# A change to a kernel

A Trainium2 kernel in Tile. Each change is traced through the code before it is run; then its result is given, and at the end why.

## The inputs

From the reference program:

~~~python
kernel_name = 'mk_sandwich_d1_jaxref_r4_62c996'
~~~

The reference program's inputs, by name, type and shape:

~~~text
L0_attn_video: float32 [8, 512, 256]
L0_attn_Wq: float32 [256, 256]
L0_attn_bq: float32 [256]
L0_attn_Wk: float32 [256, 256]
L0_attn_bk: float32 [256]
L0_attn_Wv: float32 [256, 256]
L0_attn_bv: float32 [256]
L0_attn_Wo: float32 [256, 256]
L0_attn_bo: float32 [256]
L0_attn_proj: float32 [64, 16]
L0_attn_W1: float32 [1024, 256]
L0_attn_b1: float32 [1024]
L0_attn_W2: float32 [256, 1024]
L0_attn_b2: float32 [256]
L0_attn_g2: float32 [256]
L0_attn_be2: float32 [256]
L0_attn_g3: float32 [256]
L0_attn_be3: float32 [256]
L0_ffn_gate_w: float32 [8, 256]
L0_ffn_ln_w: float32 [256]
L0_ffn_ln_b: float32 [256]
L0_ffn_fc1s: float32 [8, 1024, 256]
L0_ffn_b1s: float32 [8, 1024]
L0_ffn_fc2s: float32 [8, 256, 1024]
L0_ffn_b2s: float32 [8, 256]
~~~

## The kernel

This version passes the check below. Parts that the changes do not touch are left out, as marked.

~~~python
from contextlib import ExitStack
import concourse.bass as bass
import concourse.tile as tile
from concourse import bass_isa, mybir
from concourse.bass import ts
from concourse.masks import make_identity
from concourse._compat import with_exitstack
F32 = mybir.dt.float32
BF = mybir.dt.bfloat16
I32 = mybir.dt.int32
AF = mybir.ActivationFunctionType
ALU = mybir.AluOpType
AX = mybir.AxisListType
PSUM = bass.MemoryType.PSUM
# ... lines 15 to 18 left out
def performer_moe_kernel(
# ... lines 20 to 30 left out
    cols: bass.AP,
# ... lines 32 to 36 left out
):
    nc = tc.nc
    P = 128
    T, D = x_in.shape
    NB, NT = 8, 4
    NC = T // P
    TB = NT * P
    KD = D // P
    H, DH, M = 16, 16, 64
    HC = H // KD
    FF = w1.shape[1]
    NF = FF // P
    E = gw.shape[1]
    CAP = T // E
    NJ = CAP // P
    XG = D + E + 1
    NORM = DH ** -0.25
    RATIO = M ** -0.5
    EPS_K = 1e-4
    LN_EPS = 1e-5
    const = ctx.enter_context(tc.tile_pool(name="const", bufs=1))
# ... lines 58 to 72 stand in the diff
    nc.gpsimd.iota(mod_i, pattern=[[-1, P]], base=P, channel_multiplier=1)
    nc.vector.tensor_scalar(mod_i, mod_i, E - 1, None, ALU.bitwise_and)
    same = sp.tile([P, P], BF, name="same")
    nc.vector.tensor_scalar(same, mod_i, 0.0, None, ALU.is_equal)
    before = sp.tile([P, P], BF, name="before")
    nc.gpsimd.affine_select(
        out=before, in_=same, compare_op=ALU.is_gt, fill=0.0,
        base=0, pattern=[[1, P]], channel_multiplier=-1,
    )
    ones_w = sp.tile([P, 2 * P], BF, name="ones_w")
    nc.gpsimd.memset(ones_w, 1.0)
    one_c = sp.tile([P, 1], F32, name="one_c")
    nc.gpsimd.memset(one_c, 1.0)
    pcol = sp.tile([P, 1], F32, name="pcol")
    nc.gpsimd.iota(
        pcol, pattern=[[0, 1]], base=0, channel_multiplier=1,
        allow_small_or_imprecise_dtypes=True,
    )
    ccol = sp.tile([P, NC, NJ], BF, name="ccol")
    nc.gpsimd.iota(
# ... lines 93 to 98 stand in the diff
        allow_small_or_imprecise_dtypes=True,
    )
    def row(i):
        return rows_sb[:, i, :]
    def row_n(i, n):
        return rows_sb[:, i : i + 1, :].to_broadcast([P, n, D])
    def ln_stats(src, n, tag):
        st = small.tile([P, n, 6], F32, tag="st", name=f"st_{tag}")
# ... lines 107 to 113 stand in the diff
        return mv, rs
    def plain(dst, src, mv, rs, i):
        nc.vector.tensor_scalar(
            dst, src, mv[:, i, 0:1], rs[:, i : i + 1], ALU.subtract, ALU.mult
        )
    def affine(dst, src, mv, rs, i, gi, bi):
        nc.vector.scalar_tensor_tensor(
            dst, src, mv[:, i, 0:1], row(gi), ALU.subtract, ALU.mult
# ... lines 122 to 127 stand in the diff
        for i in range(n):
            plain(dst[:, i, :], src[:, i, :], mv, rs, i)
        return mv, rs
    def ln_affine(dst, src, n, gi, bi, tag):
        mv, rs = ln_stats(src, n, tag)
        for i in range(n):
            affine(dst[:, i, :], src[:, i, :], mv, rs, i, gi, bi)
    def transposed(pool, dst, src, tag):
        for c in range(KD):
            pt = pool.tile([P, TB], F32, tag="mm", name=f"pt_{tag}_{c}")
            for t in range(NT):
                nc.tensor.transpose(pt[:, ts(t, P)], src[:, t, ts(c, P)], ident)
            nc.scalar.copy(dst[:, c, :], pt)
    with ExitStack() as attn:
        ps_px = attn.enter_context(tc.tile_pool(name="ps_px", bufs=2, space=PSUM))
        ps_mm = attn.enter_context(tc.tile_pool(name="ps_mm", bufs=3, space=PSUM))
        ps_sm = attn.enter_context(tc.tile_pool(name="ps_sm", bufs=1, space=PSUM))
        wp = attn.enter_context(tc.tile_pool(name="w", bufs=1))
        a2 = attn.enter_context(tc.tile_pool(name="a2", bufs=2))
        a1 = attn.enter_context(tc.tile_pool(name="a1", bufs=1))
        x0s = {}
        def load_x(b):
            x0 = a2.tile([P, NT, D], F32, tag="x0", name=f"x0_{b}", bufs=4)
            nc.sync.dma_start(
                x0, x_in[b * TB : (b + 1) * TB, :].rearrange("(t p) d -> p t d", p=P)
            )
            x0s[b] = x0
        wq_sb = wp.tile([P, KD, D], F32, name="wq_sb")
        wk_sb = wp.tile([P, KD, D], F32, name="wk_sb")
        wv_sb = wp.tile([P, KD, D], F32, name="wv_sb")
        wo_sb = wp.tile([P, KD, D], F32, name="wo_sb")
        w1_sb = wp.tile([P, KD, FF], F32, name="w1_sb")
        w2_sb = wp.tile([P, NF, D], F32, name="w2_sb")
        gw_sb = wp.tile([P, KD, E], F32, name="gw_sb")
        pj = wp.tile([P, HC, M], F32, name="pj")
        nc.gpsimd.memset(pj, 0.0)
        nc.sync.dma_start(wk_sb, wk.rearrange("(c p) o -> p c o", p=P))
        nc.sync.dma_start(wq_sb, wq.rearrange("(c p) o -> p c o", p=P))
        nc.scalar.dma_start(cols_sb, cols)
        for h in range(HC):
            nc.scalar.dma_start(pj[h * DH : (h + 1) * DH, h, :], projT)
        nc.vector.tensor_scalar(pj, pj, NORM, None, ALU.mult)
        nc.sync.dma_start(wv_sb, wv.rearrange("(c p) o -> p c o", p=P))
# ... lines 171 to 178 left out
        hsel = wp.tile([P, HC], F32, name="hsel")
        nc.gpsimd.memset(hsel, 0.5 * NORM * NORM)
        nc.gpsimd.affine_select(
            out=hsel, in_=hsel, compare_op=ALU.is_ge, fill=0.0,
            base=0, pattern=[[-DH, HC]], channel_multiplier=1,
        )
        nc.gpsimd.affine_select(
            out=hsel, in_=hsel, compare_op=ALU.is_ge, fill=0.0,
            base=DH - 1, pattern=[[DH, HC]], channel_multiplier=-1,
        )
        v_augs, ctxs = [], []
        for i in range(2):
            va = wp.tile([P, NT, H, DH + 1], F32, name=f"v_aug{i}")
            nc.gpsimd.memset(va, 1.0)
            v_augs.append(va)
            cb = wp.tile([P, H // 2, 2, DH + 1], F32, name=f"ctxb{i}")
            nc.gpsimd.memset(cb, 0.0)
            ctxs.append(cb)
        def project(b, xnT, w_sb, col, tag):
            qT = a1.tile([P, KD, TB], F32, tag=f"{tag}T", name=f"{tag}T_{b}")
            sq = a1.tile([P, KD, TB], F32, tag="sq", name=f"sq{tag}_{b}")
            for c in range(KD):
                pq = ps_mm.tile([P, TB], F32, tag="mm", name=f"p{tag}_{b}_{c}")
                for kc in range(KD):
                    nc.tensor.matmul(
                        pq, w_sb[:, kc, ts(c, P)], xnT[:, kc, :],
                        start=(kc == 0), stop=(kc == KD - 1),
                    )
                nc.vector.tensor_scalar(
                    qT[:, c, :], pq, cols_sb[:, col + c : col + c + 1], None, ALU.add
                )
                nc.scalar.activation(sq[:, c, :], qT[:, c, :], AF.Square)
            pd = ps_sm.tile([P, NT, H], F32, tag="sm", name=f"pd{tag}_{b}")
            for t in range(NT):
                for c in range(KD):
                    nc.tensor.matmul(
                        pd[:, t, c * HC : (c + 1) * HC], sq[:, c, ts(t, P)], hsel,
                        start=True, stop=True,
                    )
            diag = small.tile([P, NT, H], F32, tag=f"diag{tag}", name=f"diag{tag}_{b}", bufs=2)
# ... lines 219 to 225 left out
        def raw_features(qT, t, tag):
            pxs = ps_px.tile([P, 2, KD, HG, M], F32, tag="px", name=tag)
            for c in range(KD):
                for g in range(2):
                    gs = slice(g * 64, (g + 1) * 64)
                    nc.tensor.matmul(
                        pxs[:, g, c, :, :].rearrange("p h m -> p (h m)"),
                        qT[gs, c, ts(t, P)],
# ... lines 234 to 237 left out
        xns, r1s, hTs = {}, {}, {}
        def normalise(b):
            load_x(b)
            xn = a2.tile([P, NT, D], F32, tag="xn", name=f"xn_{b}")
            ln_plain(xn, x0s[b], NT, f"a{b}")
            xns[b] = xn
        def attention(b):
            v_aug, ctxb = v_augs[b % 2], ctxs[b % 2]
            xn = xns.pop(b)
            xnT = a1.tile([P, KD, TB], F32, tag="xnT", name=f"xnT_{b}")
            transposed(ps_mm, xnT, xn, f"x{b}")
            nc.gpsimd.tensor_tensor(xn, xn, row_n(BO, NT), ALU.add)
# ... lines 250 to 254 left out
            kp = a1.tile([P, NT, H, M], F32, tag="kp", name=f"kp_{b}")
            mxk = small.tile([P, NT, H], F32, tag="mxk", name=f"mxk_{b}", bufs=2)
            for t in range(NT):
                pxs = raw_features(kT, t, f"pxk_{b}_{t}")
                for g in range(2):
                    nc.vector.tensor_reduce(
                        head_cols(mxk[:, t, :], g), pxs[:, g, :, :, :], AX.X, ALU.max
# ... lines 262 to 268 left out
            mxt = small.tile([P, H], F32, tag="mxt", name=f"mxt_{b}", bufs=2)
            nc.vector.tensor_reduce(mxt, mxk.rearrange("p t h -> p h t"), AX.X, ALU.max)
            mxa = small.tile([P, H], F32, tag="mxa", name=f"mxa_{b}", bufs=2)
            nc.gpsimd.partition_all_reduce(mxa, mxt, P, bass_isa.ReduceOp.max)
            nstab = small.tile([P, H], F32, tag="nstab", name=f"nstab_{b}", bufs=2)
            nc.vector.tensor_scalar(nstab, mxa, -1.0, None, ALU.mult)
            for t in range(NT):
                pv = ps_mm.tile([P, D], F32, tag="mm", name=f"pv_{b}_{t}")
                for kc in range(KD):
                    nc.tensor.matmul(
                        pv, xnT[:, kc, ts(t, P)], wv_sb[:, kc, :],
                        start=(kc == 0), stop=(kc == KD - 1),
                    )
                nc.vector.tensor_tensor(
# ... lines 283 to 285 left out
                    ALU.add,
# ... lines 287 to 289 left out
            def contexts(pairs):
                for hp in pairs:
                    for h in (2 * hp, 2 * hp + 1):
                        nc.scalar.activation(
                            kp[:, :, h, :], kp[:, :, h, :], AF.Exp, bias=nstab[:, h : h + 1]
# ... lines 295 to 308 left out
            r1 = a2.tile([P, NT, D], F32, tag="r1", name=f"r1_{b}", bufs=3)
            r1s[b] = r1
            qds, qpTs, ats = {}, {}, {}
            def features(t):
                qd = a2.tile([P, H, M], F32, tag="qd", name=f"qd_{b}_{t}")
                pxs = raw_features(qT, t, f"pxq_{b}_{t}")
                for g in range(2):
                    sh = small.tile([P, KD, HG], F32, tag="sh", name=f"sh_{b}_{t}_{g}")
                    nc.vector.tensor_reduce(sh, pxs[:, g, :, :, :], AX.X, ALU.max)
                    nc.vector.tensor_tensor(sh, sh, head_cols(diagq[:, t, :], g), ALU.add)
# ... lines 319 to 325 left out
            def turned(t):
                qd = qds.pop(t)
                qpT = a2.tile([P, H // 2, P], F32, tag="qpT", name=f"qpT_{b}_{t}")
                for g in range(2):
                    pt = ps_mm.tile([P, 4, P], F32, tag="mm", name=f"ptq_{b}_{t}_{g}")
                    for i in range(4):
                        hp = 4 * g + i
                        nc.tensor.transpose(
                            pt[:, i, :],
                            qd[:, 2 * hp : 2 * hp + 2, :].rearrange("p h m -> p (h m)"),
                            ident,
                        )
                    nc.scalar.activation(
                        qpT[:, 4 * g : 4 * g + 4, :], pt, AF.Copy,
                        bias=RATIO * EPS_K, scale=RATIO,
                    )
                qpTs[t] = qpT
            def read(t):
                qpT = qpTs.pop(t)
                po = ps_sm.tile([P, H, DH + 1], F32, tag="sm", name=f"po_{b}_{t}")
# ... lines 346 to 352 left out
                rden = small.tile([P, H], F32, tag="rden", name=f"rden_{b}_{t}")
                nc.vector.reciprocal(rden, po[:, :, DH])
                at = a2.tile([P, H, DH], F32, tag="at", name=f"at_{b}_{t}")
                nc.vector.tensor_tensor(
                    at, po[:, :, 0:DH], rden.unsqueeze(2).to_broadcast([P, H, DH]), ALU.mult
                )
                ats[t] = at
            def projected(t):
                at = ats.pop(t)
                pt = ps_mm.tile([P, KD, P], F32, tag="mm", name=f"pta_{b}_{t}")
                for c in range(KD):
                    nc.tensor.transpose(
                        pt[:, c, :],
                        at[:, c * HC : (c + 1) * HC, :].rearrange("p h d -> p (h d)"),
                        ident,
                    )
                atT = a2.tile([P, KD, P], F32, tag="atT", name=f"atT_{b}_{t}")
                nc.scalar.copy(atT, pt)
                pw = ps_mm.tile([P, D], F32, tag="mm", name=f"pw_{b}_{t}")
# ... lines 372 to 375 left out
                nc.vector.tensor_tensor(r1[:, t, :], pw, xn[:, t, :], ALU.add)
            half = H // 4
            for step in range(NT + 3):
# ... lines 379 to 384 left out
                if step == 1:
                    for g in range(2):
                        gs = slice(g * M, (g + 1) * M)
# ... lines 388 to 395 left out
                if step == 2 and b + 1 < NB:
                    normalise(b + 1)
                yield
        def mlp(b):
            r1 = r1s[b]
            ln_affine(r1, r1, NT, G2, BE2, f"b{b}")
            xaT = a1.tile([P, KD, TB], F32, tag="xaT", name=f"xaT_{b}")
            transposed(ps_mm, xaT, r1, f"a{b}")
            nc.gpsimd.tensor_tensor(r1, r1, row_n(B2, NT), ALU.add)
            yield
            hT = a1.tile([P, NF, TB], F32, tag="hT", name=f"hT_{b}")
            hTs[b] = hT
            for f in range(NF):
                ph = ps_mm.tile([P, TB], F32, tag="mm", name=f"ph_{b}_{f}")
                for c in range(KD):
                    nc.tensor.matmul(
                        ph, w1_sb[:, c, ts(f, P)], xaT[:, c, :],
                        start=(c == 0), stop=(c == KD - 1),
                    )
                nc.scalar.activation(
                    hT[:, f, :], ph, AF.Relu, bias=cols_sb[:, C_B1 + f : C_B1 + f + 1]
                )
                yield
            if b == NB - 1:
                return
            for t in range(NT):
                pw = ps_mm.tile([P, D], F32, tag="mm", name=f"pm_{b}_{t}")
                for f in range(NF):
                    nc.tensor.matmul(
                        pw, hT[:, f, ts(t, P)], w2_sb[:, f, :],
                        start=(f == 0), stop=(f == NF - 1),
                    )
                nc.vector.tensor_tensor(r1[:, t, :], pw, r1[:, t, :], ALU.add)
                yield
        def chosen_from(b, pl):
            lm = small.tile([P, NT], F32, tag="lm", name=f"lm_{b}")
            nc.vector.tensor_reduce(lm, pl, AX.X, ALU.max)
            ex = small.tile([P, NT, E], F32, tag="ex", name=f"ex_{b}")
            nc.vector.tensor_tensor(
                ex, pl, lm.unsqueeze(2).to_broadcast([P, NT, E]), ALU.subtract
            )
            nc.scalar.activation(ex, ex, AF.Exp)
            es = small.tile([P, NT], F32, tag="es", name=f"es_{b}")
            nc.vector.tensor_reduce(es, ex, AX.X, ALU.add)
            nc.vector.reciprocal(es, es)
            sb = scores[:, :, 2 * b : 2 * b + 2, :].rearrange("p k c e -> p c k e")
            nc.vector.tensor_tensor(
                sb, ex.rearrange("p (c k) e -> p c k e", k=2),
                es.rearrange("p (c k) -> p c k", k=2).unsqueeze(3).to_broadcast([P, 2, 2, E]),
                ALU.mult,
            )
            return sb
        def rescale(b, mv, rs, n, t0, sg):
            v2 = small.tile([P, n], F32, tag="v2", name=f"v2_{b}_{t0}")
            nc.gpsimd.tensor_tensor(v2, rs, rs, ALU.mult)
            nc.gpsimd.tensor_tensor(v2, v2, mv[:, :, 1], ALU.mult)
            nc.gpsimd.tensor_scalar(v2, v2, LN_EPS, None, ALU.add)
            nc.gpsimd.tensor_tensor(sg[:, t0 : t0 + n, 0], v2, mhalf[:, :n], ALU.pow)
        def store_inputs(b, xf, sg, sb):
            nc.gpsimd.tensor_copy(
                sg[:, :, 1 : 1 + E].rearrange("p (c k) e -> p c k e", k=2), sb
            )
# ... lines 458 to 470 stand in the diff
                nc.tensor.matmul(
                    pl[:, t, :], xfT[:, c, ts(t, P)], gw_sb[:, c, :],
                    start=(c == 0), stop=(c == KD - 1),
                )
        def gate(b):
            x0, r1 = x0s.pop(b), r1s.pop(b)
# ... lines 477 to 483 stand in the diff
            xf = a1.tile([P, NT, D], F32, tag="xf", name=f"xf_{b}", bufs=2)
            sg = small.tile([P, NT, E + 1], F32, tag="sg", name=f"sg_{b}", bufs=2)
            mv, rs = ln_plain(xf, x1b, NT, f"e{b}")
            rescale(b, mv, rs, NT, 0, sg)
            store_tokens(b, xf)
            yield
            xfT = a1.tile([P, KD, TB], F32, tag="xfT", name=f"xfT_{b}")
            transposed(ps_mm, xfT, xf, f"f{b}")
            pl = ps_sm.tile([P, NT, E], F32, tag="sm", name=f"pl_{b}")
            for t in range(NT):
                logits(xfT, pl, t)
            store_inputs(b, xf, sg, chosen_from(b, pl))
# ... lines 496 to 502 stand in the diff
            pl = ps_sm.tile([P, NT, E], F32, tag="sm", name=f"pl_{b}")
            pws, lns = {}, {}
            def product(t):
                pws[t] = ps_mm.tile([P, D], F32, tag="mm", name=f"pm_{b}_{t}")
                for f in range(NF):
                    nc.tensor.matmul(
                        pws[t], hT[:, f, ts(t, P)], w2_sb[:, f, :],
                        start=(f == 0), stop=(f == NF - 1),
                    )
            def first(t):
                tt = slice(t, t + 1)
                nc.vector.tensor_tensor(r1[:, t, :], pws.pop(t), r1[:, t, :], ALU.add)
                lns["c", t] = ln_stats(r1[:, tt, :], 1, f"c{b}_{t}")
            def second(t):
                tt = slice(t, t + 1)
                mv, rs = lns.pop(("c", t))
# ... lines 519 to 532 stand in the diff
                nc.scalar.copy(xfT[:, :, ts(t, P)], pt)
                if t > 0:
                    logits(xfT, pl, t - 1)
            for t in range(NT):
                product(t)
# ... lines 538 to 549 stand in the diff
            store_x1(b, x1b)
            for t in range(NT):
                mv, rs = lns.pop(("e", t))
                rescale(b, mv, rs, 1, t, sg)
            store_inputs(b, xf, sg, sb)
        normalise(0)
        for b in range(NB + 1):
            steps = [attention(b)] if b < NB else []
            steps += [mlp(b - 1)] if 0 <= b - 1 < NB else []
            steps += [gate(b - 2)] if 0 <= b - 2 < NB else []
            while steps:
                steps = [s for s in steps if next(s, s) is not s]
        with tc.manual_schedule():
            last(NB - 1)
    order = ctx.enter_context(ExitStack())
    order.enter_context(tc.manual_schedule())
    rp = ctx.enter_context(tc.tile_pool(name="rp", bufs=1))
    ep = ctx.enter_context(tc.tile_pool(name="ep", bufs=2))
    ps_mm = ctx.enter_context(tc.tile_pool(name="ps_me", bufs=4, space=PSUM))
    ps_tr = ctx.enter_context(tc.tile_pool(name="ps_tr", bufs=2, space=PSUM))
    ps_sm = ctx.enter_context(tc.tile_pool(name="ps_se", bufs=2, space=PSUM))
    def load_expert(e):
        w1e = ep.tile([P, KD, FF], F32, tag="w1e", name=f"w1e_{e}")
        nc.sync.dma_start(w1e, f1[e].rearrange("(c p) o -> p c o", p=P))
        w2e = ep.tile([P, NF, D], F32, tag="w2e", name=f"w2e_{e}")
        nc.sync.dma_start(w2e, f2[e].rearrange("(c p) o -> p c o", p=P))
        return w1e, w2e
    W = 2 * P
    pT = ps_tr.tile([P, 2, P], F32, tag="tr", name="pT")
    for k in range(2):
        nc.tensor.transpose(
# ... lines 581 to 591 stand in the diff
        b2s_sb.rearrange("p e d -> p (e d)"),
        b2s.rearrange("e d -> (e d)").partition_broadcast(P),
    )
    hb_i = rp.tile([P, W], I32, tag="kb", name="hb_i", bufs=2)
    nc.vector.tensor_scalar(hb_i, pTf.bitcast(I32), 15, None, ALU.logical_shift_right)
    kh = rp.tile([P, W], F32, tag="kh", name="kh")
    nc.vector.tensor_copy(kh, hb_i)
    kl = rp.tile([P, W], F32, name="kl")
    khs = rp.tile([P, W], F32, tag="kb", name="khs", bufs=2)
    def low_bits():
        lb_i = rp.tile([P, W], I32, tag="kb", name="lb_i", bufs=2)
        nc.vector.tensor_scalar(lb_i, pTf.bitcast(I32), 0x7FFF, None, ALU.bitwise_and)
        yield
        nc.vector.tensor_copy(kl, lb_i)
        yield
        nc.vector.tensor_scalar(khs, kh, 32768.0, None, ALU.mult)
        yield
    def largest(keys, tag, beside):
        u = one_c
        for i in range(15):
            scale = 2.0 ** -(14 if i == 0 else 15 - i)
            junk = rp.tile([P, W], BF, tag="junk", name=f"junk_{tag}{i}")
            cnt = small.tile([P, 1], BF, tag="cnt", name=f"cnt_{tag}{i}")
            with nc.allow_low_precision(reason="whole numbers up to 256"):
                nc.vector.scalar_tensor_tensor(
                    junk, keys, scale, u.to_broadcast([P, W]), ALU.mult, ALU.is_ge,
                    accum_out=cnt,
                )
            pt = ps_sm.tile([P, 1], F32, tag="sm", name=f"ptot_{tag}{i}")
            nc.tensor.matmul(pt, same, cnt, start=True, stop=True)
            eb = small.tile([P, 1], F32, tag="eb", name=f"eb_{tag}{i}")
            nc.vector.tensor_scalar(
                eb, u, 1.0 if i == 0 else 2.0, -0.5, ALU.mult, ALU.add
            )
            next(beside, None)
            un = small.tile([P, 1], F32, tag="un", name=f"un_{tag}{i}")
            nc.vector.scalar_tensor_tensor(un, pt, CAP - 0.5, eb, ALU.is_ge, ALU.add)
# ... lines 629 to 631 left out
    hs = small.tile([P, 1], F32, tag="hs", name="hs")
    nc.vector.tensor_scalar(hs, uh, -0.5, 32768.0, ALU.add, ALU.mult)
    kc = rp.tile([P, W], F32, tag="kh", name="kc")
    nc.vector.scalar_tensor_tensor(kc, khs, hs, kl, ALU.subtract, ALU.add)
    ul = largest(kc, "l", iter(()))
    tl_ = small.tile([P, 1], F32, tag="thl", name="thl")
    nc.vector.tensor_scalar(tl_, ul, -0.5, None, ALU.add)
    above = rp.tile([P, W], BF, name="above")
    nc.vector.tensor_scalar(above, kc, tl_, None, ALU.is_gt)
    at_thr = rp.tile([P, W], BF, name="at_thr")
    nc.vector.tensor_scalar(at_thr, kc, tl_, None, ALU.is_equal)
    rk = rp.tile([P, 2, W], F32, name="rk")
    nc.vector.tensor_tensor_scan(rk[:, 0, :], ones_w, above, 0.0, ALU.mult, ALU.add)
    nc.vector.tensor_tensor_scan(rk[:, 1, :], ones_w, at_thr, 0.0, ALU.mult, ALU.add)
    cn = small.tile([P, 2], BF, tag="cn", name="cn")
    nc.vector.tensor_copy(cn, rk[:, :, W - 1])
    po = ps_sm.tile([P, 2], F32, tag="sm", name="poff")
    nc.tensor.matmul(po, before, cn, start=True, stop=False)
    nc.tensor.matmul(po[:, 1:2], same, cn[:, 0:1], start=False, stop=True)
    for i, mask in enumerate((above, at_thr)):
        nc.vector.scalar_tensor_tensor(
            rk[:, i, :], rk[:, i, :], po[:, i : i + 1], mask, ALU.add, ALU.mult
        )
    val = rp.tile([P, 2, P], F32, name="val")
    nc.vector.tensor_tensor(
        val.rearrange("p k t -> p (k t)"), rk[:, 0, :], rk[:, 1, :], ALU.add
    )
    pv = ps_tr.tile([P, 2, NC // 2, E], F32, tag="tr", name="pslot")
    for k in range(2):
        nc.tensor.transpose(
            pv[:, k, :, :].rearrange("p c e -> p (c e)"), val[:, k, :], ident
        )
    slot_i = rp.tile([P, E, NC], I32, name="slot_i")
    nc.vector.tensor_scalar(
        slot_i.rearrange("p e q -> p q e"), pv.rearrange("p k c e -> p (k c) e"),
        -1.0, None, ALU.add,
    )
    hi_i = rp.tile([P, E, NC], I32, name="hi_i")
    nc.vector.tensor_scalar(hi_i, slot_i, 7, None, ALU.arith_shift_right)
    hi = rp.tile([P, E, NC], BF, name="hi")
    nc.vector.tensor_copy(hi, hi_i)
    lo_i = rp.tile([P, E, NC], I32, name="lo_i")
    nc.vector.tensor_scalar(lo_i, slot_i, P - 1, None, ALU.bitwise_and)
    lo = rp.tile([P, E, NC], BF, name="lo")
    nc.vector.tensor_copy(lo, lo_i)
    hots, idxs = {}, {}
    def mark(e, lo_e):
        num = ep.tile([P, NC, 2, NJ], BF, tag="num", name=f"num_{e}")
        nc.vector.tensor_tensor(
            num[:, :, 0, :], hi[:, e, :].unsqueeze(2).to_broadcast([P, NC, NJ]), jcol,
            ALU.is_equal,
        )
        nc.vector.tensor_tensor(num[:, :, 1, :], num[:, :, 0, :], ccol, ALU.mult)
        nc.vector.tensor_scalar(num[:, :, 0, :], num[:, :, 0, :], pcol, None, ALU.mult)
        hot = ep.tile([P, P, NC], BF, tag="hot", name=f"hot_{e}", bufs=1)
        for h in range(2):
            q = slice(h * NC // 2, (h + 1) * NC // 2)
            nc.vector.tensor_tensor(
                hot[:, :, q], lo_e[:, q].unsqueeze(1).to_broadcast([P, P, NC // 2]),
                lane[:, :, q], ALU.is_equal,
            )
        hots[e] = hot, num
    def number(e):
        hot, num = hots.pop(e)
        pi = ps_sm.tile([P, 2, NJ], F32, tag="sm", name=f"pi_{e}")
        for q in range(NC):
            nc.tensor.matmul(
                pi.rearrange("p a j -> p (a j)"), hot[:, :, q],
                num[:, q, :, :].rearrange("p a j -> p (a j)"),
                start=(q == 0), stop=(q == NC - 1),
            )
        tl = small.tile([P, NJ], F32, tag="tl", name=f"tl_{e}")
        nc.vector.tensor_scalar(tl, pi[:, 1, :], float(P), None, ALU.mult)
        idx = rp.tile([P, NJ], I32, name=f"idx_{e}")
        nc.vector.tensor_tensor(idx, pi[:, 0, :], tl, ALU.add)
        idxs[e] = idx
    def rows_of(dst, table, idx, j):
        this = nc.gpsimd.indirect_dma_start(
            out=dst, out_offset=None, in_=table[:, :],
            in_offset=bass.IndirectOffsetOnAxis(ap=idx[:, j : j + 1], axis=0),
            bounds_check=T - 1, oob_is_err=True,
        )
        behind(table, this)
    scattered = {}
    apart = rp.tile([1, 1], F32, name="apart")
    def scatter(table, e, j, src, op=None):
        kw = {} if op is None else {"compute_op": op}
        nc.gpsimd.memset(apart, 0.0)
        this = nc.gpsimd.indirect_dma_start(
            out=table[:, :],
            out_offset=bass.IndirectOffsetOnAxis(ap=idxs[e][:, j : j + 1], axis=0),
# ... lines 723 to 792 stand in the diff
            rows_o[e] = ep.tile([P, NJ, D], F32, tag="o", name=f"o_{e}")
        o, w2e, hT, g = rows_o[e][:, j, :], ws[e][1], hTs[e], ggs[e][:, j : j + 1]
        pw = ps_mm.tile([P, D], F32, tag="mm", name=f"pwe_{e}_{j}")
        for f in range(NF):
            nc.tensor.matmul(
                pw, hT[:, f, ts(j, P)], w2e[:, f, :], start=(f == 0), stop=(f == NF - 1)
            )
# ... lines 800 to 919 stand in the diff
    from concourse.bass_utils import run_bass_kernel_spmd
    a = {k.removeprefix("L0_"): np.asarray(v) for k, v in inputs.items()}
    def by_partition(v):
        return v.reshape(-1, 128).T
    arrays = {
        "x_in": a["attn_video"].reshape(-1, 256),
        "wq": a["attn_Wq"].T,
        "wk": a["attn_Wk"].T,
        "wv": a["attn_Wv"].T,
        "wo": a["attn_Wo"].T,
        "projT": a["attn_proj"].T,
        "w1": a["attn_W1"].T,
        "w2": a["attn_W2"].T,
        "rows": np.stack(
            [a["attn_" + n] for n in ("bv", "bo", "b2", "g2", "be2", "g3", "be3")]
        ),
        "cols": np.concatenate(
            [by_partition(a["attn_" + n]) for n in ("bq", "bk", "b1")]
            + [by_partition(a["ffn_" + n]) for n in ("b1s", "ln_w", "ln_b")],
            axis=1,
        ),
        "gw": a["ffn_gate_w"].T,
# ... lines 942 to 948 left out
    args = [
# ... lines 950 to 952 left out
    args.append(
        nc.dram_tensor("out_0", arrays["in_x_in"].shape, F32, kind="ExternalOutput").ap()
    )
    with tile.TileContext(nc) as tc:
        performer_moe_kernel(tc, *args)
    r = run_bass_kernel_spmd(nc, [arrays], core_ids=[0])
    return r.results[0]["out_0"].reshape(shape)
~~~

## The check

Each version is built for the chip and then run in the instruction-level simulator with its race detector on. The run must end, and the outputs must be finite and agree with the reference within bounds. A version can fail by a data race, a semaphore race, a deadlock, NaN or inf, wrong values, a read of memory that it has not written, or a refusal by the build. The simulator fills memory that was never written with NaN and refuses most reads of bytes that still belong to an earlier tile. Tile gives a tile its slot at its first write; tiles of one tag take their slots in the order in which the code first writes them, while other ready work may be reordered; a deadlock over slots is found when the kernel is built. The race detector takes semaphore waits and drains, with what follows from them, as order. Queue order serves between TensorE's matmuls and transposes, except in the row-tile case below; on another engine it does not order a compute instruction's write after an earlier compute instruction's read, whatever the distance. It also counts as data races, when nothing orders them, two engines on one PSUM bank and 32-partition quadrant, reads included; two matmuls from different row tiles of one tiling mode into one bank and quadrant; and two Pool instructions in which different Q7 cores both read or both write the same 16 partitions, the cores being counted from each operand's start partition. A wait on an engine's compute instruction covers its earlier compute instructions. Most reads of SBUF or PSUM bytes last written under another tensor's name are refused, padding included.

## Change 1, to the kernel above

~~~diff
--- before.py
+++ after.py
@@ -58,15 +58,13 @@
     small = ctx.enter_context(tc.tile_pool(name="small", bufs=4))
     dram = ctx.enter_context(tc.tile_pool(name="dram", bufs=1, space=DRAM))
     xg = dram.tile([T, XG], F32, name="xg")
-    acc = dram.tile([T, D], F32, name="acc")
-    x1d = dram.tile([T, D], F32, name="x1d")
+    acc = dram.tile([T, 2 * D], F32, name="acc")
     ident = const.tile([P, P], F32, name="ident")
     make_identity(nc, ident)
     mhalf = const.tile([P, NT], F32, name="mhalf")
     nc.gpsimd.memset(mhalf, -0.5)
     rows_sb = const.tile([P, 7, D], F32, name="rows_sb")
     cols_sb = const.tile([P, cols.shape[1]], F32, name="cols_sb")
-    x1 = const.tile([P, NC, D], F32, name="x1")
     scores = const.tile([P, 2, NC // 2, E], F32, name="scores")
     sp = ctx.enter_context(tc.tile_pool(name="sp", bufs=1))
     mod_i = sp.tile([P, P], I32, name="mod_i")
@@ -93,6 +91,11 @@
         ccol, pattern=[[1, 2], [2, NC // 2], [0, NJ]], base=0, channel_multiplier=0,
         allow_small_or_imprecise_dtypes=True,
     )
+    lane = sp.tile([P, P, NC], BF, name="lane")
+    nc.gpsimd.iota(
+        lane, pattern=[[1, P], [0, NC]], base=0, channel_multiplier=0,
+        allow_small_or_imprecise_dtypes=True,
+    )
     jcol = sp.tile([P, NC, NJ], BF, name="jcol")
     nc.gpsimd.iota(
         jcol, pattern=[[0, NC], [1, NJ]], base=0, channel_multiplier=0,
@@ -107,7 +110,7 @@
         mv = small.tile([P, n, 2], F32, tag="mv", name=f"mv_{tag}")
         rs = small.tile([P, n], F32, tag="rs", name=f"rs_{tag}")
         for i in range(n):
-            nc.vector.bn_stats(st[:, i, :], src[:, i, :])
+            nc.vector.bn_stats(st[:, i, :], src[:, i, 0:D])
             nc.vector.bn_aggr(mv[:, i, :], st[:, i, :])
         nc.gpsimd.tensor_scalar(rs, mv[:, :, 1], LN_EPS, None, ALU.add)
         nc.gpsimd.tensor_tensor(rs, rs, mhalf[:, :n], ALU.pow)
@@ -122,6 +125,14 @@
         )
         nc.vector.scalar_tensor_tensor(
             dst, dst, rs[:, i : i + 1], row(bi), ALU.mult, ALU.add
+        )
+    def shift(mv, rs, n, tag):
+        nb = small.tile([P, n], F32, tag="nb", name=f"nb_{tag}")
+        nc.vector.scalar_tensor_tensor(nb, mv[:, :, 0], -1.0, rs, ALU.mult, ALU.mult)
+        return nb
+    def on_scalar(dst, src, nb, rs, i):
+        nc.scalar.activation(
+            dst, src, AF.Identity, bias=nb[:, i : i + 1], scale=rs[:, i : i + 1]
         )
     def ln_plain(dst, src, n, tag):
         mv, rs = ln_stats(src, n, tag)
@@ -458,13 +469,13 @@
             rows_b = xg[b * TB : (b + 1) * TB, :].rearrange("(t p) d -> p t d", p=P)
             nc.sync.dma_start(rows_b[:, :, D:XG], sg)
         def store_tokens(b, xf):
-            for table in (acc, xg[:, 0:D]):
+            for table in (acc[:, 0:D], xg[:, 0:D]):
                 nc.sync.dma_start(
                     table[b * TB : (b + 1) * TB, :].rearrange("(t p) d -> p t d", p=P), xf
                 )
         def store_x1(b, x1b):
             nc.sync.dma_start(
-                x1d[b * TB : (b + 1) * TB, :].rearrange("(t p) d -> p t d", p=P), x1b
+                acc[b * TB : (b + 1) * TB, D:].rearrange("(t p) d -> p t d", p=P), x1b
             )
         def logits(xfT, pl, t):
             for c in range(KD):
@@ -477,7 +488,7 @@
             ln_affine(r1, r1, NT, G3, BE3, f"c{b}")
             yield
             ln_plain(r1, r1, NT, f"d{b}")
-            x1b = x1[:, b * NT : (b + 1) * NT, :]
+            x1b = a1.tile([P, NT, D], F32, tag="x1", name=f"x1_{b}", bufs=2)
             nc.gpsimd.tensor_tensor(x1b, r1, x0, ALU.add)
             store_x1(b, x1b)
             yield
@@ -496,7 +507,7 @@
         def last(b):
             hT = hTs.pop(b)
             x0, r1 = x0s.pop(b), r1s.pop(b)
-            x1b = x1[:, b * NT : (b + 1) * NT, :]
+            x1b = a1.tile([P, NT, D], F32, tag="x1", name=f"x1_{b}", bufs=2)
             xf = a1.tile([P, NT, D], F32, tag="xf", name=f"xf_{b}", bufs=2)
             sg = small.tile([P, NT, E + 1], F32, tag="sg", name=f"sg_{b}", bufs=2)
             xfT = a1.tile([P, KD, TB], F32, tag="xfT", name=f"xfT_{b}")
@@ -519,14 +530,15 @@
                 affine(r1[:, t, :], r1[:, t, :], mv, rs, 0, G3, BE3)
                 lns["d", t] = ln_stats(r1[:, tt, :], 1, f"d{b}_{t}")
             def third(t):
+                mv, rs = lns.pop(("d", t))
+                on_scalar(r1[:, t, :], r1[:, t, :], shift(mv, rs, 1, f"d{b}_{t}"), rs, 0)
+            def fourth(t):
                 tt = slice(t, t + 1)
-                mv, rs = lns.pop(("d", t))
-                plain(r1[:, t, :], r1[:, t, :], mv, rs, 0)
                 nc.vector.tensor_tensor(x1b[:, t, :], r1[:, t, :], x0[:, t, :], ALU.add)
                 lns["e", t] = ln_stats(x1b[:, tt, :], 1, f"e{b}_{t}")
-            def fourth(t):
+            def fifth(t):
                 mv, rs = lns["e", t]
-                plain(xf[:, t, :], x1b[:, t, :], mv, rs, 0)
+                on_scalar(xf[:, t, :], x1b[:, t, :], shift(mv, rs, 1, f"e{b}_{t}"), rs, 0)
                 pt = ps_mm.tile([P, KD, P], F32, tag="mm", name=f"pt_f{b}_{t}")
                 for c in range(KD):
                     nc.tensor.transpose(pt[:, c, :], xf[:, t, ts(c, P)], ident)
@@ -538,12 +550,14 @@
             first(0)
             second(0)
             for t in range(1, NT):
+                third(t - 1)
                 first(t)
-                third(t - 1)
+                fourth(t - 1)
                 second(t)
-                fourth(t - 1)
+                fifth(t - 1)
             third(NT - 1)
             fourth(NT - 1)
+            fifth(NT - 1)
             logits(xfT, pl, NT - 1)
             sb = chosen_from(b, pl)
             store_tokens(b, xf)
@@ -581,11 +595,6 @@
             pT[:, k, :], scores[:, k, :, :].rearrange("p c e -> p (c e)"), ident
         )
     pTf = pT.rearrange("p k t -> p (k t)")
-    lane = rp.tile([P, P, NC], BF, name="lane")
-    nc.gpsimd.iota(
-        lane, pattern=[[1, P], [0, NC]], base=0, channel_multiplier=0,
-        allow_small_or_imprecise_dtypes=True,
-    )
     ws = {0: load_expert(0)}
     b2s_sb = rp.tile([P, E, D], F32, name="b2s_sb")
     nc.sync.dma_start(
@@ -723,70 +732,70 @@
             in_=src, in_offset=None,
             bounds_check=T - 1, oob_is_err=True, **kw,
         )
-        group, those = scattered.setdefault(table.name, (e, []))
-        if group != e:
+        groups = scattered.setdefault(table.name, {})
+        if e not in groups:
             behind(table, this)
-            those = []
-        for other in those:
+        for other in groups.setdefault(e, []):
             tc.declare_no_dep(this.ins, other.ins, reason="different rows")
-        scattered[table.name] = e, those + [this]
-    def behind(table, this):
-        for other in scattered.get(table.name, (None, []))[1]:
+        groups[e].append(this)
+        return this
+    def behind(table, this, e=None):
+        groups = scattered.get(table.name, {})
+        for other in groups.get(max(groups, default=0) if e is None else e, []):
             tc.add_manual_dep(
                 this.ins, other.ins.name,
                 mybir.DependencyInfo(mybir.DependencyClass.Sync, mybir.DependencyReason.DATA),
                 reason="each tile of a scatter has rows of its own",
             )
-    ys, yTs, ggs, zgs, x1gs, hTs, phs, zs, lns, rows_o = {}, {}, {}, {}, {}, {}, {}, {}, {}, {}
+    ys, yTs, ggs, zgs, hTs, zs, lns, rows_o = {}, {}, {}, {}, {}, {}, {}, {}
+    L0 = E - 3
+    loads = []
     def gather(e, js=range(NJ)):
         if e not in ys:
             ys[e] = ep.tile([P, NJ, XG], F32, tag="y", name=f"y_{e}")
         for j in js:
             rows_of(ys[e][:, j, :], xg, idxs[e], j)
-    def gather_x1(e, js=range(NJ)):
-        if e not in x1gs:
-            x1gs[e] = ep.tile([P, NJ, D], F32, tag="x1g", name=f"x1g_{e}")
-        for j in js:
-            rows_of(x1gs[e][:, j, :], x1d, idxs[e], j)
-    def gather_sum(e, js=range(NJ)):
-        if e not in zgs:
-            zgs[e] = ep.tile([P, NJ, D], F32, tag="zg", name=f"zg_{e}")
-        for j in js:
+    def gather_sum(e):
+        zgs[e] = ep.tile([P, NJ, 2 * D], F32, tag="zg", name=f"zg_{e}", bufs=3)
+        for j in range(NJ):
             rows_of(zgs[e][:, j, :], acc, idxs[e], j)
     def normalised(e, js=range(NJ)):
         y = ys[e]
-        if e not in ggs:
-            ggs[e] = small.tile([P, NJ], F32, tag="gg", name=f"gg_{e}")
         for j in js:
             nc.vector.tensor_scalar(
                 y[:, j, 0:D], y[:, j, 0:D], y[:, j, D : D + 1], None, ALU.mult
             )
-            nc.vector.tensor_copy(ggs[e][:, j : j + 1], y[:, j, D + 1 + e : D + 2 + e])
-    def turn(e):
-        y = ys.pop(e)
-        yT = ep.tile([P, KD, CAP], F32, tag="yT", name=f"yT_{e}")
-        yTs[e] = yT
+    def keep_scores(e):
+        ggs[e] = small.tile([P, NJ], F32, tag="gg", name=f"gg_{e}")
+        nc.vector.tensor_copy(ggs[e], ys[e][:, :, D + 1 + e])
+    def turn(e, js=range(NJ)):
+        y = ys[e]
+        if e not in yTs:
+            yTs[e] = ep.tile([P, KD, CAP], F32, tag="yT", name=f"yT_{e}")
+        w = len(js) * P
         for c in range(KD):
-            pt = ps_tr.tile([P, CAP], F32, tag="tr", name=f"pt_y{e}_{c}")
-            for j in range(NJ):
-                nc.tensor.transpose(pt[:, ts(j, P)], y[:, j, ts(c, P)], ident)
+            pt = ps_tr.tile([P, w], F32, tag="tr", name=f"pt_y{e}_{c}_{js[0]}")
+            for i, j in enumerate(js):
+                nc.tensor.transpose(pt[:, ts(i, P)], y[:, j, ts(c, P)], ident)
             nc.scalar.activation(
-                yT[:, c, :], pt, AF.Identity,
+                yTs[e][:, c, js[0] * P : js[0] * P + w], pt, AF.Identity,
                 bias=cols_sb[:, C_LNB + c : C_LNB + c + 1],
                 scale=cols_sb[:, C_LNW + c : C_LNW + c + 1],
             )
-    def hidden(e, f):
-        if f == 0:
+    def hidden(e, f, cols=slice(0, CAP)):
+        if e not in hTs:
             hTs[e] = ep.tile([P, NF, CAP], F32, tag="hTe", name=f"hTe_{e}")
         w1e, yT = ws[e][0], yTs[e]
-        ph = ps_mm.tile([P, CAP], F32, tag="mm", name=f"phe_{e}_{f}")
+        ph = ps_mm.tile(
+            [P, cols.stop - cols.start], F32, tag="mm", name=f"phe_{e}_{f}_{cols.start}"
+        )
         for c in range(KD):
             nc.tensor.matmul(
-                ph, w1e[:, c, ts(f, P)], yT[:, c, :], start=(c == 0), stop=(c == KD - 1)
+                ph, w1e[:, c, ts(f, P)], yT[:, c, cols], start=(c == 0), stop=(c == KD - 1)
             )
         col = C_B1S + e * NF + f
         nc.scalar.activation(
-            hTs[e][:, f, :], ph, AF.Gelu_apprx_tanh, bias=cols_sb[:, col : col + 1]
+            hTs[e][:, f, cols], ph, AF.Gelu_apprx_tanh, bias=cols_sb[:, col : col + 1]
         )
     def weighted(e, j):
         if j == 0:
@@ -800,120 +809,140 @@
         nc.scalar.activation(o, pw, AF.Copy, scale=g)
         nc.vector.scalar_tensor_tensor(o, b2s_sb[:, e, :], g, o, ALU.mult, ALU.add)
     def add_rows(e, j):
-        scatter(acc, e, j, rows_o[e][:, j, :], ALU.add)
+        this = scatter(acc, e, j, rows_o[e][:, j, :], ALU.add)
+        for load in loads:
+            tc.declare_no_dep(
+                this.ins, load.ins, reason="what this adds to is written over in the result"
+            )
     def load_z(b):
-        zs[b] = ep.tile([P, NT, D], F32, tag="z", name=f"z_{b}", bufs=4)
+        zs[b] = ep.tile([P, NT, 2 * D], F32, tag="z", name=f"z_{b}", bufs=3)
         this = nc.sync.dma_start(
             zs[b], acc[b * TB : (b + 1) * TB, :].rearrange("(t p) d -> p t d", p=P)
         )
-        behind(acc, this)
-    def stats(key, t, n):
-        mv, rs = ln_stats(t, n, f"z{key}")
-        lns[key] = mv, rs
-    def apply(key, t, n, part=None):
-        if part in (None, 0):
-            mv, rs = lns[key]
-            nb = small.tile([P, n], F32, tag="nb", name=f"nb_{key}")
-            nc.vector.scalar_tensor_tensor(nb, mv[:, :, 0], -1.0, rs, ALU.mult, ALU.mult)
-            lns[key] = nb, rs
-        nb, rs = lns[key]
-        for i in range(n) if part is None else range(part * n // 2, (part + 1) * n // 2):
-            nc.scalar.activation(
-                t[:, i, :], t[:, i, :], AF.Identity,
-                bias=nb[:, i : i + 1], scale=rs[:, i : i + 1],
-            )
+        behind(acc, this, L0 - 1)
+        for e in range(L0, E):
+            for other in scattered[acc.name].get(e, []):
+                tc.declare_no_dep(
+                    this.ins, other.ins, reason="what that adds to is written over in the result"
+                )
+        loads.append(this)
     def S(b):
-        stats(b, zs[b], NT)
-    def A(b, part):
-        apply(b, zs[b], NT, part)
-    def X(b, eng):
+        lns[b] = ln_stats(zs[b], NT, f"z{b}")
+    def A(b, ts_=range(NT)):
+        if ts_[0] == 0:
+            mv, rs = lns[b]
+            lns[b] = shift(mv, rs, NT, f"z{b}"), rs
+        z, (nb, rs) = zs[b], lns[b]
+        for t in ts_:
+            on_scalar(z[:, t, 0:D], z[:, t, 0:D], nb, rs, t)
+    def X(b):
         z = zs.pop(b)
-        eng.tensor_tensor(z, z, x1[:, b * NT : (b + 1) * NT, :], ALU.add)
+        nc.vector.tensor_tensor(z[:, :, 0:D], z[:, :, 0:D], z[:, :, D:], ALU.add)
         nc.sync.dma_start(
-            out[b * TB : (b + 1) * TB, :].rearrange("(t p) d -> p t d", p=P), z
-        )
+            out[b * TB : (b + 1) * TB, :].rearrange("(t p) d -> p t d", p=P), z[:, :, 0:D]
+        )
+    def sum_rows(e, j):
+        zj = zgs[e][:, j, 0:D]
+        nc.vector.tensor_tensor(zj, zj, rows_o[e][:, j, :], ALU.add)
+    def SR(e):
+        lns["r", e] = ln_stats(zgs[e], NJ, f"r{e}")
+    def AR(e, js=range(NJ)):
+        if js[0] == 0:
+            mv, rs = lns["r", e]
+            lns["r", e] = shift(mv, rs, NJ, f"r{e}"), rs
+        z, (nb, rs) = zgs[e], lns["r", e]
+        for j in js:
+            on_scalar(z[:, j, 0:D], z[:, j, 0:D], nb, rs, j)
+    def XR(e):
+        z = zgs[e]
+        nc.vector.tensor_tensor(z[:, :, 0:D], z[:, :, 0:D], z[:, :, D:], ALU.add)
+    def finish_row(e, j):
+        mv, rs = lns.pop(("r", e, j))
+        zj = zgs[e][:, j, :]
+        plain(zj[:, 0:D], zj[:, 0:D], mv, rs, 0)
+        nc.vector.tensor_tensor(zj[:, 0:D], zj[:, 0:D], zj[:, D:], ALU.add)
+    def put_rows(e, js=range(NJ)):
+        for j in js:
+            scatter(out, e, j, zgs[e][:, j, 0:D])
     mark(0, lo[:, 0, :])
     number(0)
     gather(0)
     lo1 = rp.tile([P, NC], BF, name="lo1")
     nc.gpsimd.tensor_copy(lo1, lo[:, 1, :])
-    normalised(0)
-    turn(0)
+    halves = (range(0, NJ // 2), range(NJ // 2, NJ))
+    for js in halves:
+        normalised(0, js)
+        turn(0, js)
+    keep_scores(0)
     ws[1] = load_expert(1)
-    DV, PO = nc.vector, nc.gpsimd
-    A1, A2 = E - 2, E - 1
     beside = {}
-    def at(e, f, *fns):
-        beside.setdefault((e, f), []).extend(fns)
-    n = lambda fn, *a: (lambda: fn(*a))
-    at(0, 0, n(mark, 1, lo1))
-    at(0, 3, n(number, 1))
-    at(0, 4, n(gather, 1))
-    at(0, 8, n(normalised, 1))
+    def at(e, f, fn, *args):
+        beside.setdefault((e, f), []).append(lambda: fn(*args))
+    at(0, 0, mark, 1, lo1)
+    at(0, 3, number, 1)
+    at(0, 4, gather, 1)
+    at(0, 8, normalised, 1)
+    at(0, 8, keep_scores, 1)
     for e in range(2, E):
-        at((e - 2) // 2 if e > 2 else 0, 9 if e % 2 == 0 else 3, n(mark, e, lo[:, e, :]))
-        at((e - 2) // 2 if e > 2 else 0, 10 if e % 2 == 0 else 6, n(number, e))
-        at(e - 1, 0, n(gather, e))
-        at(e - 1, 5, n(normalised, e))
+        k = (e - 2) // 2 if e > 2 else 0
+        at(k, 9 if e % 2 == 0 else 3, mark, e, lo[:, e, :])
+        at(k, 10 if e % 2 == 0 else 6, number, e)
+        at(e - 1, 0, gather, e)
+        at(e - 1, 5, normalised, e)
+        at(e - 1, 5, keep_scores, e)
     for e in range(1, E):
-        at(e - 1, 9, n(turn, e))
+        at(e - 1, 9, turn, e)
         if e + 1 < E:
             at(e, 0, lambda e=e: ws.__setitem__(e + 1, load_expert(e + 1)))
-    at(A1 - 1, 5, n(gather_x1, A1))
-    at(A1 - 2, 5, n(gather_x1, A2))
-    at(A1, 1, n(gather_sum, A1), *[n(load_z, b) for b in range(4)])
-    at(A2, 1, n(gather_sum, A2))
-    at(A1, 4, n(S, 0))
-    at(A1, 6, n(S, 1), n(A, 0, 0))
-    at(A1, 7, n(A, 0, 1))
-    at(A1, 8, n(X, 0, PO), n(load_z, 4), n(S, 2), n(A, 1, None))
-    at(A1, 9, n(X, 1, DV), n(load_z, 5))
-    at(A1, 10, n(A, 2, None), n(S, 3))
-    at(A1, 11, n(X, 2, PO), n(load_z, 6), n(A, 3, None))
-    at(A2, 0, n(X, 3, DV), n(load_z, 7), n(S, 4))
-    at(A2, 2, n(S, 5), n(A, 4, 0))
-    at(A2, 3, n(A, 4, 1))
-    at(A2, 4, n(X, 4, PO), n(S, 6), n(A, 5, 0))
-    at(A2, 5, n(A, 5, 1), n(X, 5, DV))
-    at(A2, 6, n(S, 7), n(A, 6, 0))
-    at(A2, 7, n(A, 6, 1), n(X, 6, PO))
-    def sum_rows(e, j):
-        zj = zgs[e][:, j, :]
-        nc.vector.tensor_tensor(zj, zj, rows_o[e][:, j, :], ALU.add)
-    def finish_rows(e, j):
-        mv, rs = lns.pop((e, j))
-        zj = zgs[e][:, j, :]
-        plain(zj, zj, mv, rs, 0)
-        nc.vector.tensor_tensor(zj, zj, x1gs[e][:, j, :], ALU.add)
-    for j in range(NJ):
-        at(A1, 8 + j, n(sum_rows, A1, j))
-        at(A2, j * 2, lambda j=j: stats((A1, j), zgs[A1][:, j : j + 1, :], 1))
-        at(A2, j * 2 + 1, n(finish_rows, A1, j))
-    at(A2, 8, n(A, 7, None), n(X, 7, DV))
+    for e in range(L0, E):
+        at(e, 1, gather_sum, e)
+        for j in range(NJ):
+            at(e, 8 + j, sum_rows, e, j)
+    for b in range(3):
+        at(L0, 1, load_z, b)
+    a, b, c = L0, L0 + 1, L0 + 2
+    plan = [
+        (a, 6, S, 0), (a, 8, S, 1), (a, 9, A, 0), (a, 10, X, 0), (a, 10, load_z, 3),
+        (a, 10, A, 1), (a, 10, S, 2), (a, 11, X, 1), (a, 11, load_z, 4), (a, 11, A, 2),
+        (b, 0, X, 2), (b, 0, load_z, 5), (b, 0, S, 3), (b, 2, A, 3, range(0, 2)),
+        (b, 3, A, 3, range(2, 4)), (b, 3, S, 4), (b, 5, X, 3), (b, 5, load_z, 6),
+        (b, 6, SR, a),
+        (b, 8, A, 4), (b, 8, S, 5), (b, 9, X, 4), (b, 9, load_z, 7), (b, 9, A, 5),
+        (b, 10, AR, a), (b, 10, X, 5), (b, 10, S, 6), (b, 11, A, 6), (b, 11, XR, a),
+        (c, 0, X, 6), (c, 0, S, 7), (c, 2, A, 7, range(0, 2)), (c, 3, A, 7, range(2, 4)),
+        (c, 3, SR, b), (c, 4, X, 7), (c, 5, AR, b, range(0, 2)), (c, 6, AR, b, range(2, 4)),
+        (c, 7, XR, b), (c, 8, put_rows, a), (c, 9, put_rows, b),
+    ]
+    for item in plan:
+        at(*item)
     for e in range(E):
-        for f in range(NF):
-            hidden(e, f)
-            for fn in beside.get((e, f), []):
-                fn()
+        if e == 0:
+            for js in halves:
+                for f in range(NF):
+                    hidden(e, f, slice(js[0] * P, (js[-1] + 1) * P))
+                    if js[0] > 0:
+                        for fn in beside.get((e, f), []):
+                            fn()
+        else:
+            for f in range(NF):
+                hidden(e, f)
+                for fn in beside.get((e, f), []):
+                    fn()
         for j in range(NJ):
             weighted(e, j)
-            if e < A2:
+            if e < E - 1:
                 add_rows(e, j)
-            else:
-                sum_rows(e, j)
-                stats((e, j), zgs[e][:, j : j + 1, :], 1)
             for fn in beside.get((e, 8 + j), []):
                 fn()
-            if e == A2:
-                if j == 1:
-                    for i in range(NJ):
-                        scatter(out, A1, i, zgs[A1][:, i, :])
-                if j >= 1:
-                    finish_rows(e, j - 1)
-                    scatter(out, e, j - 1, zgs[e][:, j - 1, :])
+            if e == E - 1:
+                if j > 0:
+                    finish_row(e, j - 1)
+                    if j == NJ - 1:
+                        put_rows(e, range(j))
+                lns["r", e, j] = ln_stats(zgs[e][:, j : j + 1, :], 1, f"r{e}_{j}")
         ws.pop(e)
-    finish_rows(A2, NJ - 1)
-    scatter(out, A2, NJ - 1, zgs[A2][:, NJ - 1, :])
+    finish_row(E - 1, NJ - 1)
+    put_rows(E - 1, range(NJ - 1, NJ))
 def kernel(**inputs):
     import numpy as np
     import concourse.bacc as bacc
~~~

### Trace

1. The hunks in order.
- `acc` widens to `[T, 2 * D]`; `x1d` and the constant `x1` go.
- `lane` and its iota move from `rp` to `sp`.
- `bn_stats` reads `0:D`.
- New `shift` (tag `nb`) and `on_scalar`.
- `store_tokens` writes `acc[:, 0:D]`, `store_x1` writes `acc[:, D:]`.
- `x1b` becomes an `a1` tile, tag `x1`, bufs 2, in `gate` and `last`.
- `last` gains `fifth` and a new order.
- `scattered` keeps a list per expert; `behind` takes `e`.
- `zg` is `2 * D` wide, bufs 3; `keep_scores`; `turn` and `hidden` take halves.
- `add_rows` and `load_z` declare no dependence on each other; `z` is `2 * D` wide, bufs 3.
- New plan with `L0 = E - 3`; new expert loop.

2. Sizes. D = 256, T = NB·TB = 4096, NC = 32, KD = 2. H = 16, HC = 8. The transposed `scores` rows hold (NC//2)·E = 128 entries, so E = 8. CAP = 512, NJ = 4. The slots `8 + j` follow f = 0..7, so NF = 8. L0 = 5, so a, b, c = 5, 6, 7.

3. The changed scatter and its operands. `add_rows` calls `scatter(acc, e, j, rows_o[e][:, j, :], ALU.add)`. Inside, the destination is `out=table[:, :]`, unchanged. The source is `o = ep.tile([P, NJ, D])` sliced at j, so 128 rows of 256 floats. Before the change `acc` was `[T, D]`, and each index named a row of 256 floats. After it, `table[:, :]` is `[4096, 512]`, and each index on axis 0 names a row of 512 floats. Is the destination narrowed anywhere? `store_tokens` uses `acc[:, 0:D]` and `store_x1` uses `D:`, but `add_rows` passes `acc` whole, and line `out=table[:, :]` takes all columns. The intent is an add into columns 0..255 with a row pitch of 512. The gathers match in width: `zgs[e][:, j, :]` is 512 wide against `acc`, and `ys` is XG wide against `xg`. The scatters into `out` match as well, 256 against 256. Only this one differs. How the builder relates the source width to the table row is not printed, and the Trainium skill does not say. If the run length is taken from the SBUF side and the pitch from the table, the add lands in the right columns. If widths must be equal, the build refuses. The question stays open.

4. SBUF in the attention phase. `x1` was 32·256·4 = 32 KiB and goes. `x1b` adds 2 × 4 KiB and `lane` adds 128·32·2 = 8 KiB. The net change is −16 KiB. `lane` is written by its iota before `mark` reads it.

5. SBUF in the expert phase. `x1` −32 KiB, `x1g` −8 KiB, `zg` from 8 to 24 KiB, `z` from 16 to 24 KiB. The net change is −16 KiB, so space closes.

6. `last`. For each t the order is first, second, third, fourth, fifth. Keys `c`, `d` are popped after being set; `e` stays until `rescale`. Tags `mv` and `rs` have 4 slots. Allocation order: c0, d0, c1, e0, d1, c2, e1, d2, c3, e2, d3, e3. The e tiles live until `rescale` at the end. When d3 is written, e0, e1, e2 are live and c3 is in use. In `second(3)`, `affine` reads c3 before `ln_stats` writes d3. `rs` of d3 is written on GpSimd and needs a free slot: e0, e1, e2 and c3 take four, and c3 is released after `affine`. Then e3 needs d3 released; `third(3)` precedes `fourth(3)`, so it is. Earlier, c3 is written in `first(3)` after `third(2)` has read d2, with e0, e1 live. No slot cycle appears.

7. Tag `y`, bufs 2. `ys[e]` is no longer popped, but release follows the last access. y0 is last read by `keep_scores(0)`; gather 2 comes at (1,0). y1 is turned at (0,9), before gather 3 at (2,0). `keep_scores` reads column D+1+e, within XG = D+E+1 for e ≤ 7.

8. Halves for expert 0. `turn(0, range(0,2))` writes `yT` columns 0..255, the second call 256..511. `hidden` with `slice(0,256)` then `slice(256,512)` fills `hTe` whole before `weighted`. The `beside` calls run once, in the second half. `mark` for e=2 at (0,9), e=3 at k=0 slot 3. In slot (0,3), `number(1)` is listed before `mark(3)`, so `hot` with one buffer is read first. `number(3)` at (0,6), then `mark(2)` at (0,9), `number(2)` at (0,10). Later pairs alternate the same way.

9. Tag `z`, bufs 3. Loads 0..2 at (5,1). Load 3 follows X0, 4 follows X1, 5 follows X2, 6 follows X3, 7 follows X4. Each slot is freed by an earlier store. S, A, X order holds for 0..7: for example S5 (b,8), A5 (b,9), X5 (b,10). Tag `zg` has three tiles for three slots.

10. Small tags in the plan. r5 stats are made at (6,6) and live to (6,10). Meanwhile z4 is consumed at (6,8), z5 at (6,9), z6 made at (6,10) after AR. At most three are live. Each `finish_row(e, j-1)` for expert 7 precedes the next stats, and `sum_rows(7, j)` at `8 + j` precedes stats j.

11. Ordering on `acc`. `load_z` waits on expert 4's four scatters through `behind(acc, this, L0 - 1)`; each group waits on the previous one. `gather_sum(5)` at (5,1) waits on group 4, `gather_sum(6)` on group 5, `gather_sum(7)` on group 6, by `max(groups)`. The scatters of expert 5 come after `gather_sum(5)` as an ordinary tracked hazard.

12. Loads against adds of experts 5 and 6. Load 3 at (5,10) reads rows 1536..2047 of `acc` while `add_rows(5, ·)` may be accumulating there, and both directions are declared independent. These are a read and a write of the same DRAM bytes with no wait. The Trainium skill, DMA: Bandwidth & Descriptors, says an accumulating DMA holds nothing between its read and write. Do waits arise otherwise? Load 3 waits for X0's store; that chain includes no completion of a scatter of expert 5. Loads 0..2 finish before S0..S2, yet `add_rows(5,0)` at j=0 depends on `weighted`, on VectorE after S0 only. The removed `load_z` at (A1,1)..(A2,0) called `behind(acc, this)`, which waited on the latest group; loads 4..6 at (A1,8..11) thus waited on the A1 scatters issued so far, and later scatters were tracked. That order is now removed on purpose. The check takes waits and drains as order; nothing printed makes a declaration count as one.

13. Values. Rows touched by experts 5..7 are rewritten in `out` by `put_rows` in order 5, 6, 7, after all X stores, so the values would be right.

14. Weighing. The width question of step 3 would come first but rests on an unseen builder rule. The unordered load and accumulate on `acc` in step 12 follow from printed lines, since the gathered rows spread over all blocks. The forecast is a data race on `acc`, first between a `load_z` and `add_rows(5, j)`.

Verdict before the run: it fails with a data race (chance of passing: 35 in 100).

### Result

The version failed with a data race.

~~~text
RaceCondition: Single-core race (core 0)
WRITE(acc_64) without proper synchronization with prior op READ(acc_64) that updates DMAHW1_49 to 160, but this WRITE only waited on DMAHW1_49 >= 144. Both are SDMA packets (numbered per (queue, engine) ring, over the whole run, in the order their producers registered them): prior is packets on HWDGE queue of SP (qSPDynamicHW) engines 0,1,2,3,4,5,6,7,8,9,10,11,12,13,14,15 (#62 on engine 0); current is packet #52 on SWDGE queue 0 (qPoolDynamic) engine 8: different DMA queues, and nothing but a waited semaphore orders packets across queues. Remedy: wait the earlier DMA's semaphore before issuing [cut]
Prior Instruction I-6566 :  SP DMACopy out=[dt.float32@z_1_6565_set:[[2048, 128], [512, 4], [1, 512]]] in=[dt.float32@acc_64_set+262144:[[512, 128], [65536, 4], [1, 512]]] queue=qSPDynamicHW mode=Copy oob_is_err=True cce_op=AluOpType.bypass single_packet=False ant_dge_precooked=True  update:S[DMAHW1_49]+=16
Current Instruction I-6627 :  PL DMACopy wait:S[DVE_49]>=1446 out=[dt.float32@acc_64_set:[[512, 4096], [1, 512]]] in=[dt.float32@o_5_6612_set:[[1024, 128], [1, 256]], dt.int32@idx_5_5922_set:[[4, 128], [1, 1]], R[Pool_val_4095_6625]] queue=qPoolDynamic mode=Copy oob_is_err=True cce_op=AluOpType.add single_packet=False ant_dge_precooked=False  update:S[DMASW4_49]+=16
~~~

## Trying a fix

Step 12 found it: `add_rows(5, ·)`, I-6627, writes `acc` while `load_z(1)`, I-6566, reads it; the write waits for DMAHW1_49 at 144, not 160. Both `declare_no_dep` loops go; `behind(acc, this)` must again name the newest group. The message's remedy is cut.

~~~diff
--- before.py
+++ after.py
@@ -750,5 +750,4 @@
     ys, yTs, ggs, zgs, hTs, zs, lns, rows_o = {}, {}, {}, {}, {}, {}, {}, {}
     L0 = E - 3
-    loads = []
     def gather(e, js=range(NJ)):
         if e not in ys:
@@ -810,9 +809,5 @@
         nc.vector.scalar_tensor_tensor(o, b2s_sb[:, e, :], g, o, ALU.mult, ALU.add)
     def add_rows(e, j):
-        this = scatter(acc, e, j, rows_o[e][:, j, :], ALU.add)
-        for load in loads:
-            tc.declare_no_dep(
-                this.ins, load.ins, reason="what this adds to is written over in the result"
-            )
+        scatter(acc, e, j, rows_o[e][:, j, :], ALU.add)
     def load_z(b):
         zs[b] = ep.tile([P, NT, 2 * D], F32, tag="z", name=f"z_{b}", bufs=3)
@@ -820,11 +815,5 @@
             zs[b], acc[b * TB : (b + 1) * TB, :].rearrange("(t p) d -> p t d", p=P)
         )
-        behind(acc, this, L0 - 1)
-        for e in range(L0, E):
-            for other in scattered[acc.name].get(e, []):
-                tc.declare_no_dep(
-                    this.ins, other.ins, reason="what that adds to is written over in the result"
-                )
-        loads.append(this)
+        behind(acc, this)
     def S(b):
         lns[b] = ln_stats(zs[b], NT, f"z{b}")
~~~

A scatter again waits for earlier loads, and a load for every scatter issued so far in the newest group, whose first scatter waited for the group before. All these waits point backward in the code, so no cycle arises, and no tile grows. The main risk is a later fault that the stop in expert 5 hid, in the new finishing plan or in the values. Chance of passing: 80 in 100.

The patched version passed the check.

The pass confirms that the order put back closes the race and that the check finds no other fault behind it; it was not run on a chip. The patch cures the fault: loads and adds wait for each other again. It gives up the overlap of these loads with the adds of experts 5 and 6, which the change wanted. The parameter `e` of `behind` is now never passed and could go.

## Why change 1 failed

The rule is in the message: only a waited semaphore orders packets across queues; the Trainium skill, DMA: Bandwidth & Descriptors, agrees. Before the change, `behind(acc, this)` and the tracked hazard, with no declaration against it, protected such loads and adds on `acc`.

By the code only the checker objects: a load loses no write, normalisation is per row, and `put_rows` rewrites the rows in `out` after every `X` store (not run on a chip).

The trace in hindsight. Step 12 decided it. It led with load 3, but its line "on VectorE after S0 only" describes the reported pair.

The runs settle step 3. The build accepted a 256-wide source against the 512-wide table, and the patched version keeps that scatter for experts 0..6 with values that pass, so it was no second fault.

The sizes of step 2 fit the message: `acc` has 4096 rows of 512 floats and `o_5` has 1024 floats per partition, so D = 256, NJ = 4, CAP = 512 and E = 8. Step 8's "in the second half" holds for slots 0 to 7 only; slots 8 to 11 of expert 0 run after both halves, beside `weighted`, and the order that the step gives stands. Step 14's "spread over all blocks" was a guess about the data; the message lists the write over all 4096 rows. Step 13's values were not reached in the failing version; the patched version keeps its order of `put_rows` and passes.

To carry over. Where a change adds `declare_no_dep` between two accesses of the same DRAM tile, at least one of them a write, check whether their bytes can overlap and, if so, whether something still orders them: semaphore waits and drains, with what follows from them, or a queue order that covers that pair. Between DMAs on different queues only a waited semaphore does. That the loaded value is overwritten later does not order the two accesses.
